# A change to a kernel

A Trainium2 kernel in raw Bass. Each change is traced through the code before it is run; then its result is given, and at the end why.

## The inputs

From the reference program:

~~~python
kernel_name = 'mk_adj_resnorm_d2_adj_r2_b72ab8'
_drawn_inputs = setup_inputs
def setup_inputs(seed: int=0):
    np.random.seed(seed)
    _w = jnp.asarray
    def _rec_inputs():
        import jax
        import jax.numpy as jnp
        _gk = jax.random.key(seed)
        x = -0.0002928 + 1 * jax.random.normal(jax.random.fold_in(_gk, 1), (128, 128, 256), jnp.float32)
        _a = jax.random.bernoulli(jax.random.fold_in(_gk, 2), 0.0625, (128, 128, 128))
        _a = jnp.logical_or(_a, jnp.swapaxes(_a, -1, -2))
        _a = jnp.logical_or(_a, jnp.eye(128, dtype=bool))
        _af = _a.astype(jnp.float32)
        _af = _af * jax.random.uniform(jax.random.fold_in(_gk, 3), (128, 128, 128), jnp.float32, 0.05, 1)
        adj = _af
        return (x, adj)
    x, adj = _rec_inputs()
    def _L0_gnn_setup():
        import jax, jax.numpy as jnp
        import numpy as np
        B, N, DIN, DOUT, K = (4, 1024, 256, 256, 3)
        key = jax.random.key(seed)
        ks = jax.random.split(key, 8)
        X = jax.random.normal(ks[0], (B, N, DIN), dtype=jnp.float32)
        A = jax.random.uniform(ks[1], (B, N, N), dtype=jnp.float32)
        Wv = jax.random.normal(ks[2], (DIN, DOUT), dtype=jnp.float32) * 0.02
        bv = jax.random.normal(ks[3], (DOUT,), dtype=jnp.float32) * 0.02
        aw = jax.random.normal(ks[4], (2 * DOUT, 1), dtype=jnp.float32) * 0.05
        ab = jax.random.normal(ks[5], (1,), dtype=jnp.float32) * 0.05
        Wk = jax.random.normal(ks[6], (K, DIN, DOUT), dtype=jnp.float32) * 0.02
        bk = jax.random.normal(ks[7], (K, DOUT), dtype=jnp.float32) * 0.02
        return {'X': X, 'A': A, 'Wv': Wv, 'bv': bv, 'aw': aw, 'ab': ab, 'Wk': Wk, 'bk': bk}
    _L0_gnn_all = _L0_gnn_setup()
    _L0_gnn_in = {k: v for k, v in _L0_gnn_all.items() if k in ('Wv', 'bv', 'aw', 'ab', 'Wk', 'bk')}
    del _L0_gnn_all
    def _L1_gnn_setup():
        import jax, jax.numpy as jnp
        import numpy as np
        EPS = 1e-06
        key = jax.random.key(seed)
        k1, k2, k3 = jax.random.split(key, 3)
        B, N, F, O = (8, 2048, 256, 256)
        x = jax.random.normal(k1, (B, N, F), dtype=jnp.float32)
        adj = jax.random.uniform(k2, (B, N, N), dtype=jnp.float32)
        W = jax.random.normal(k3, (O, 2 * F), dtype=jnp.float32) * (1.0 / np.sqrt(2 * F))
        return {'x': x, 'adj': adj, 'W': W}
    _L1_gnn_all = _L1_gnn_setup()
    _L1_gnn_in = {k: v for k, v in _L1_gnn_all.items() if k in ('W',)}
    del _L1_gnn_all
    return {'x': x, 'adj': adj, 'L0_gnn_Wv': _L0_gnn_in['Wv'], 'L0_gnn_bv': _L0_gnn_in['bv'], 'L0_gnn_aw': _L0_gnn_in['aw'], 'L0_gnn_ab': _L0_gnn_in['ab'], 'L0_gnn_Wk': _L0_gnn_in['Wk'], 'L0_gnn_bk': _L0_gnn_in['bk'], 'L1_gnn_W': _L1_gnn_in['W']}
def setup_inputs(seed=0):
    import zlib
    import numpy as np
    out = dict(_drawn_inputs(seed))
    spreads = {}
    factors = {'L0_gnn_Wv': 4.412, 'L0_gnn_bv': 23.531, 'L0_gnn_aw': 4.499}
    for name, (base, spread) in spreads.items():
        noise = np.random.default_rng([zlib.crc32(name.encode()), seed]).standard_normal(out[name].shape)
        drawn = base * np.exp(spread * noise) if base else spread * noise
        out[name] = jnp.asarray(drawn.astype(out[name].dtype))
    for name, factor in factors.items():
        out[name] = (out[name] * factor).astype(out[name].dtype)
    return out
~~~

## The kernel

This version passes the check below.

~~~python
from contextlib import ExitStack
import concourse.bass as bass
from concourse import mybir
ALU = mybir.AluOpType
ACT = mybir.ActivationFunctionType
F32 = mybir.dt.float32
F32R = mybir.dt.float32r
P = 128
D = 256
C = D // P
GP = 2
LEAK = 0.2
LN_EPS = 1e-5
ROW_EPS = 1e-12
DEG_EPS = 1e-6
def wait_count(eng, sem, count):
    if not (isinstance(count, int) and count <= 0):
        eng.wait_ge(sem, count)
def graph_layers_kernel(nc, xt, adj, x, adjt, wk, wvt, aw, bv, ab, bk, w1, out):
    NP = xt.shape[0]
    LEAD, LAG = 3, 4
    LOOP0 = 6
    LOOP1 = NP - LEAD - (NP - LEAD) % 2
    def there(r):
        return not isinstance(r, int) or 0 <= r < NP
    def steps(eng, step):
        for p in range(-LEAD, LOOP0):
            step(p, p % 2)
        with eng.Fori(LOOP0, LOOP1, 2) as i:
            step(i, 0)
            step(i + 1, 1)
        for p in range(LOOP1, NP + LAG):
            step(p, p % 2)
    def dma_count(r, k):
        return (r - k) * 8 + 16
    with ExitStack() as ctx:
        def sb(name, shape, dt=F32):
            return ctx.enter_context(nc.sbuf_tensor(name, shape, dt))
        def psum(name, shape):
            return ctx.enter_context(nc.psum_tensor(name, shape, F32))
        def sem(name):
            return ctx.enter_context(nc.semaphore(name))
        def sem2(name):
            return [sem(f"{name}_0"), sem(f"{name}_1")]
        ps_m = psum("ps_m", [P, GP, 512])
        ps_z = psum("ps_z", [P, GP, 512])
        ps_q = psum("ps_q", [P, GP, 512])
        ps_x = psum("ps_x", [P, GP, C, P])
        ps_u = psum("ps_u", [P, 2, GP, P])
        ident = sb("ident", [P, P])
        ones = sb("ones", [P, P])
        ones_r = sb("ones_r", [P, P], F32R)
        half = sb("half", [P, GP])
        wk_raw = sb("wk_raw", [P, C, 3 * D])
        w1_raw = sb("w1_raw", [P, C, 2 * D])
        w01_hi = sb("w01_hi", [P, C, 2 * D], F32R)
        w01_lo = sb("w01_lo", [P, C, 2 * D], F32R)
        w2s_hi = sb("w2s_hi", [P, C, D + 2], F32R)
        w2s_lo = sb("w2s_lo", [P, C, D + 2], F32R)
        w1_hi = sb("w1_hi", [P, C, 2 * D], F32R)
        w1_lo = sb("w1_lo", [P, C, 2 * D], F32R)
        wvt_sb = sb("wvt_sb", [P, C, D])
        aw_sb = sb("aw_sb", [P, C, 2])
        bv_sb = sb("bv_sb", [P, C])
        ws = sb("ws", [P, C, 2])
        cprod = sb("cprod", [P, 4])
        chalf = sb("chalf", [P, 1])
        bk_raw = sb("bk_raw", [P, D])
        bias_r = sb("bias_r", [P, D], F32R)
        bias_t = sb("bias_t", [P, D], F32R)
        xt_raw = sb("xt_raw", [P, 2, GP * C * P])
        adj_sb = sb("adj_sb", [P, 2, GP * P])
        x_sb = sb("x_sb", [P, 2, GP * D])
        adjt_raw = sb("adjt_raw", [P, 2, GP * P])
        xt_hi = sb("xt_hi", [P, 2, GP * C * P], F32R)
        xt_lo = sb("xt_lo", [P, 2, GP * C * P], F32R)
        xw2_hi = sb("xw2_hi", [P, 2, GP, D], F32R)
        xw2_lo = sb("xw2_lo", [P, 2, GP, D], F32R)
        score = sb("score", [P, GP, 2])
        e_sum = sb("e_sum", [P, GP, P])
        e_leaky = sb("e_leaky", [P, GP * P])
        e_exp = sb("e_exp", [P, GP, P])
        alpha = sb("alpha", [P, GP, P])
        rowsum = sb("rowsum", [P, GP])
        rowinv = sb("rowinv", [P, GP])
        trans = sb("trans", [P, GP, P])
        tt_hi = sb("tt_hi", [P, GP, P], F32R)
        tt_lo = sb("tt_lo", [P, GP, P], F32R)
        z_hi = sb("z_hi", [P, GP, D], F32R)
        z_lo = sb("z_lo", [P, GP, D], F32R)
        y1 = sb("y1", [P, GP, D])
        bn6 = sb("bn6", [P, GP, 6])
        mv = sb("mv", [P, GP, 2])
        var1 = sb("var1", [P, GP])
        rstd1 = sb("rstd1", [P, GP])
        x1 = sb("x1", [P, 2, GP, D])
        x1t_hi = sb("x1t_hi", [P, GP, C, P], F32R)
        x1t_lo = sb("x1t_lo", [P, GP, C, P], F32R)
        adjt_hi = sb("adjt_hi", [P, 2, GP * P], F32R)
        adjt_lo = sb("adjt_lo", [P, 2, GP * P], F32R)
        self_sb = sb("self_sb", [P, GP, D])
        q_hi = sb("q_hi", [P, GP, D + 2], F32R)
        q_lo = sb("q_lo", [P, GP, D], F32R)
        deg = sb("deg", [P, GP])
        deginv = sb("deginv", [P, GP])
        o_sum = sb("o_sum", [P, GP, D])
        y2 = sb("y2", [P, 2, GP, D])
        sum2 = sb("sum2", [P, 2, GP])
        nmean2 = sb("nmean2", [P, 2, GP])
        sq_out = sb("sq_out", [P, GP, D])
        sq2 = sb("sq2", [P, 2, GP])
        var2 = sb("var2", [P, 2, GP])
        rstd2 = sb("rstd2", [P, 2, GP])
        shift2 = sb("shift2", [P, 2, GP])
        out_sb = sb("out_sb", [P, 2, GP, D])
        s_sw = sem("score_weights_loaded")
        s_w2_in, s_w01_in, s_w1_in = sem("w2_loaded"), sem("w01_loaded"), sem("w1_loaded")
        s_zero = sem("bias_rows_zeroed")
        s_bk = sem("bias_rows_loaded")
        s_fill = sem("ident_filled")
        s_id = sem("ident_ready")
        s_const = sem("consts_ready")
        s_ws = sem("score_weights_in_psum")
        s_ab = sem("ab_loaded")
        s_cp = sem("score_const_products")
        s_cs = sem("score_const_in_psum")
        s_dset = sem("dve_setup_chain")
        s_w2s = sem("w2_and_score_weights_split")
        s_w01 = sem("w01_and_biases_split")
        s_w1 = sem("w1_split")
        s_w01_hi, s_w1_hi = sem("w01_hi_ready"), sem("w1_hi_ready")
        s_chalf = sem("score_const_ready")
        xt_in, adj_in, x_in, adjt_in = sem2("xt_in"), sem2("adj_in"), sem2("x_in"), sem2("adjt_in")
        stored = sem2("out_stored")
        s_xt_hi, s_xt_lo, s_xt_used = sem("xt_hi_ready"), sem("xt_lo_ready"), sem("xt_used")
        s_xw2 = sem2("xw2_in_psum")
        s_xw2_hi, s_xw2_lo = sem2("xw2_hi_ready"), sem2("xw2_lo_ready")
        s_score = sem("score_ready")
        s_u = sem("src_score_in_psum")
        s_esum, s_leaky, s_exp = sem("e_sum_ready"), sem("e_leaky_ready"), sem("e_exp_ready")
        s_alpha, s_rowinv, s_trans = sem("alpha_ready"), sem("rowinv_ready"), sem("trans_ready")
        s_tt, s_tt_hi, s_tt_lo = sem("tt_in_psum"), sem("tt_hi_ready"), sem("tt_lo_ready")
        s_z, s_z_hi, s_z_lo = sem2("z_in_psum"), sem2("z_hi_ready"), sem2("z_lo_ready")
        s_h = sem2("h_in_psum")
        s_y1 = sem2("y1_ready")
        s_bn, s_mv, s_var1 = sem2("y1_stats"), sem2("mv_ready"), sem("var1_ready")
        s_rstd1 = sem("rstd1_ready")
        s_x1 = sem2("x1_ready")
        s_x1t, s_x1t_hi, s_x1t_lo = sem("x1t_in_psum"), sem("x1t_hi_ready"), sem("x1t_lo_ready")
        s_adjt_hi, s_adjt_lo = sem("adjt_hi_ready"), sem("adjt_lo_ready")
        s_pq, s_q_hi, s_q_lo, s_self = sem2("x1w_in_psum"), sem2("q_hi_ready"), sem2("q_lo_ready"), sem2("self_ready")
        s_agg = sem2("agg_in_psum")
        s_deg, s_deginv = sem("deg_ready"), sem("deginv_ready")
        s_o = sem2("o_sum_ready")
        s_y2, s_nmean2, s_sq2, s_var2 = sem2("y2_ready"), sem("nmean2_ready"), sem2("sq2_ready"), sem("var2_ready")
        s_rstd2, s_shift2, s_out = sem("rstd2_ready"), sem("shift2_ready"), sem("out_ready")
        block = ctx.enter_context(nc.Block())
        @block.sync
        def _(sp):
            def load_xt(r, k):
                wait_count(sp, s_xt_hi, r - 1)
                wait_count(sp, s_xt_lo, r - 1)
                sp.dma_start(xt_raw[:, k, :], xt[r]).then_inc(xt_in[k], 16)
            def load_adj(r, k):
                wait_count(sp, s_alpha, r - 1)
                sp.dma_start(adj_sb[:, k, :], adj[r]).then_inc(adj_in[k], 16)
            def load_x(r, k):
                wait_count(sp, s_y1[1], r - 1)
                sp.dma_start(x_sb[:, k, :], x[r]).then_inc(x_in[k], 16)
            def load_adjt(r, k):
                wait_count(sp, s_adjt_hi, r - 1)
                wait_count(sp, s_adjt_lo, r - 1)
                sp.dma_start(adjt_raw[:, k, :], adjt[r]).then_inc(adjt_in[k], 16)
            def store(r, k):
                sp.wait_ge(s_out, r + 1)
                sp.dma_start(out[r], out_sb[:, k, :, :].rearrange("p g d -> p (g d)")).then_inc(stored[k], 16)
            def step(p, k):
                if there(p - 4):
                    store(p - 4, k)
                if isinstance(p, int) and p == -1:
                    sp.dma_start(w1_raw[:], w1).then_inc(s_w1_in, 16)
                if there(p + 3):
                    load_xt(p + 3, 1 - k)
                if there(p + 2):
                    load_adj(p + 2, k)
                if there(p):
                    load_adjt(p, k)
                if there(p + 1):
                    load_x(p + 1, 1 - k)
            steps(sp, step)
            for k in range(2):
                sp.wait_ge(stored[k], 16 * ((NP + 1 - k) // 2))
        @block.tensor
        def _(pe):
            pe.wait_ge(s_sw, 48)
            for c in range(C):
                for k in range(C):
                    mm = nc.tensor.matmul(ps_m[:, 0, 2 * c:2 * c + 2], wvt_sb[:, k, c * P:(c + 1) * P],
                                          aw_sb[:, k, :], start=(k == 0), stop=(k == C - 1))
            mm.then_inc(s_ws, 1)
            pe.wait_ge(s_const, 1)
            pe.wait_ge(s_ab, 16)
            pe.wait_ge(s_cp, 1)
            nc.tensor.matmul(ps_m[:, 1, 0:3], ones[:, :], cprod[:, 0:3], start=True, stop=True).then_inc(s_cs, 1)
            pe.wait_ge(s_w2s, 1)
            pe.wait_ge(s_id, 1)
            def halves(acc, st_hi, st_lo, mv_hi, mv_lo, start, stop, wide=None):
                nc.tensor.matmul(acc(mv_hi), st_hi, mv_hi, start=start, stop=False, skip_group_check=True)
                nc.tensor.matmul(acc(mv_lo), st_hi, mv_lo, start=False, stop=False, skip_group_check=True)
                return nc.tensor.matmul(acc(mv_hi), st_lo, mv_hi, start=False, stop=stop, skip_group_check=True)
            def project2(r, k):
                pe.wait_ge(s_xt_hi, r + 1)
                pe.wait_ge(s_xt_lo, r + 1)
                for g in range(GP):
                    wait_count(pe, s_xw2_lo[g], r)
                    for c in range(C):
                        cols = slice((g * C + c) * P, (g * C + c + 1) * P)
                        mm = halves(lambda m: ps_m[:, g, 0:m.shape[-1]], xt_hi[:, k, cols], xt_lo[:, k, cols],
                                    w2s_hi[:, c, :], w2s_lo[:, c, :], c == 0, c == C - 1)
                    mm.then_inc(s_xw2[g], 1)
            def project01(r, k, g):
                wait_count(pe, s_y1[g], r)
                for c in range(C):
                    cols = slice((g * C + c) * P, (g * C + c + 1) * P)
                    mm = halves(lambda m: ps_z[:, g, 0:m.shape[-1]], xt_hi[:, k, cols], xt_lo[:, k, cols],
                                w01_hi[:, c, :], w01_lo[:, c, :], c == 0, False)
                if g == GP - 1:
                    mm.then_inc(s_xt_used, 1)
            def spread_source(r):
                pe.wait_ge(s_score, r + 1)
                wait_count(pe, s_tt_lo, r)
                for g in range(GP):
                    mm = nc.tensor.transpose(ps_u[:, 0, g, :], score[:, g, 0:1].to_broadcast([P, P]), ident[:, :])
                mm.then_inc(s_u, 1)
            def transpose_t(r):
                pe.wait_ge(s_trans, r + 1)
                for g in range(GP):
                    mm = nc.tensor.transpose(ps_u[:, 1, g, :], trans[:, g, :], ident[:, :])
                mm.then_inc(s_tt, 1)
            def hop1(r, k):
                pe.wait_ge(s_tt_hi, r + 1)
                pe.wait_ge(s_tt_lo, r + 1)
                for g in range(GP):
                    pe.wait_ge(s_xw2_hi[g], r + 1)
                    pe.wait_ge(s_xw2_lo[g], r + 1)
                    halves(lambda m: ps_z[:, g, D:2 * D], tt_hi[:, g, :], tt_lo[:, g, :],
                           xw2_hi[:, k, g, :], xw2_lo[:, k, g, :], False, False).then_inc(s_z[g], 1)
            def hop2(r):
                for g in range(GP):
                    pe.wait_ge(s_z_hi[g], r + 1)
                    pe.wait_ge(s_z_lo[g], r + 1)
                    nc.tensor.matmul(ps_z[:, g, 0:D], ones_r[:, :], bias_r[:, :], start=False, stop=False,
                                     skip_group_check=True)
                    halves(lambda m: ps_z[:, g, 0:D], tt_hi[:, g, :], tt_lo[:, g, :],
                           z_hi[:, g, :], z_lo[:, g, :], False, True).then_inc(s_h[g], 1)
            def transpose_x1(r, k):
                wait_count(pe, s_x1t_lo, r)
                for g in range(GP):
                    pe.wait_ge(s_x1[g], r + 1)
                    for c in range(C):
                        mm = nc.tensor.transpose(ps_x[:, g, c, :], x1[:, k, g, c * P:(c + 1) * P], ident[:, :])
                mm.then_inc(s_x1t, 1)
            def project_x1(r, g):
                pe.wait_ge(s_x1t_hi, r + 1)
                wait_count(pe, s_o[g], r)
                for c in range(C):
                    nc.tensor.matmul(ps_q[:, g, :], x1t_hi[:, g, c, :], w1_hi[:, c, :], start=(c == 0),
                                     stop=False, skip_group_check=True)
                    nc.tensor.matmul(ps_q[:, g, :], x1t_hi[:, g, c, :], w1_lo[:, c, :], start=False,
                                     stop=False, skip_group_check=True)
                pe.wait_ge(s_x1t_lo, r + 1)
                for c in range(C):
                    mm = nc.tensor.matmul(ps_q[:, g, :], x1t_lo[:, g, c, :], w1_hi[:, c, :], start=False,
                                          stop=(c == C - 1), skip_group_check=True)
                mm.then_inc(s_pq[g], 1)
            def aggregate(r, k):
                pe.wait_ge(s_adjt_hi, r + 1)
                pe.wait_ge(s_adjt_lo, r + 1)
                for g in range(GP):
                    pe.wait_ge(s_self[g], r + 1)
                    pe.wait_ge(s_q_hi[g], r + 1)
                    pe.wait_ge(s_q_lo[g], r + 1)
                    cols = slice(g * P, (g + 1) * P)
                    halves(lambda m: ps_q[:, g, 0:m.shape[-1]], adjt_hi[:, k, cols], adjt_lo[:, k, cols],
                           q_hi[:, g, :], q_lo[:, g, :], True, True).then_inc(s_agg[g], 1)
            def step(p, k):
                if there(p + 1):
                    project2(p + 1, 1 - k)
                if there(p):
                    if isinstance(p, int) and p == 0:
                        pe.wait_ge(s_w01, 1)
                    project01(p, k, 0)
                if there(p - 2):
                    aggregate(p - 2, k)
                if there(p):
                    transpose_t(p)
                    project01(p, k, 1)
                if there(p - 1):
                    transpose_x1(p - 1, 1 - k)
                if there(p):
                    hop1(p, k)
                if there(p + 1):
                    spread_source(p + 1)
                if isinstance(p, int) and p == 1:
                    pe.wait_ge(s_w1, 1)
                if there(p - 1):
                    project_x1(p - 1, 0)
                if there(p):
                    hop2(p)
                if there(p - 1):
                    project_x1(p - 1, 1)
            steps(pe, step)
        @block.scalar
        def _(act):
            def copy_score(r):
                act.wait_ge(s_xw2[0], r + 1)
                act.wait_ge(s_xw2[1], r + 1)
                wait_count(act, s_u, r)
                nc.scalar.activation(score[:, :, :], ps_m[:, :, D:D + 2], ACT.Identity,
                                     bias=chalf[:, 0:1]).then_inc(s_score, 1)
            def split_xw2(r, k, g):
                wait_count(act, s_z[g], r - 1)
                nc.scalar.activation(xw2_hi[:, k, g, :], ps_m[:, g, 0:D], ACT.Copy).then_inc(s_xw2_hi[g], 1)
            def split_tt(r):
                act.wait_ge(s_tt, r + 1)
                wait_count(act, s_h[1], r)
                nc.scalar.activation(tt_hi[:, :, :], ps_u[:, 1, :, :], ACT.Copy).then_inc(s_tt_hi, 1)
            def split_adjt(r, k):
                act.wait_ge(adjt_in[k], dma_count(r, k))
                wait_count(act, s_agg[1], r - 1)
                nc.scalar.activation(adjt_hi[:, k, :], adjt_raw[:, k, :], ACT.Copy).then_inc(s_adjt_hi, 1)
            def split_x1t(r):
                act.wait_ge(s_x1t, r + 1)
                wait_count(act, s_pq[1], r)
                nc.scalar.activation(x1t_hi[:, :, :, :], ps_x[:, :, :, :], ACT.Copy).then_inc(s_x1t_hi, 1)
            def add_scores(r):
                act.wait_ge(s_u, r + 1)
                act.wait_ge(s_score, r + 1)
                wait_count(act, s_leaky, r)
                for g in range(GP):
                    a = nc.scalar.activation(e_sum[:, g, :], ps_u[:, 0, g, :], ACT.Identity,
                                             bias=score[:, g, 1:2])
                a.then_inc(s_esum, 1)
            def split_z(r, g):
                act.wait_ge(s_z[g], r + 1)
                wait_count(act, s_h[g], r)
                nc.scalar.activation(z_hi[:, g, :], ps_z[:, g, D:2 * D], ACT.Copy).then_inc(s_z_hi[g], 1)
            def square_y2(r, k):
                act.wait_ge(s_nmean2, r + 1)
                wait_count(act, s_var2, r - 1)
                for g in range(GP):
                    wait_count(act, s_sq2[g], r)
                    nc.scalar.activation(sq_out[:, g, :], y2[:, k, g, :], ACT.Square, bias=nmean2[:, k, g:g + 1],
                                         accum_out=sq2[:, k, g:g + 1]).then_inc(s_sq2[g], 1)
            def split_xt(r, k):
                act.wait_ge(xt_in[k], dma_count(r, k))
                wait_count(act, s_xt_used, r - 1)
                nc.scalar.activation(xt_hi[:, k, :], xt_raw[:, k, :], ACT.Copy).then_inc(s_xt_hi, 1)
            def exponential(r):
                act.wait_ge(s_leaky, r + 1)
                wait_count(act, s_alpha, r)
                nc.scalar.activation(e_exp[:, :, :], e_leaky[:, :].rearrange("p (g n) -> p g n", g=GP),
                                     ACT.Exp).then_inc(s_exp, 1)
            def split_q(r, g):
                act.wait_ge(s_pq[g], r + 1)
                wait_count(act, s_o[g], r)
                nc.scalar.activation(self_sb[:, g, :], ps_q[:, g, 0:D], ACT.Copy).then_inc(s_self[g], 1)
                wait_count(act, s_agg[g], r)
                nc.scalar.activation(q_hi[:, g, 0:D], ps_q[:, g, D:2 * D], ACT.Copy).then_inc(s_q_hi[g], 1)
            def scale_rows(r):
                act.wait_ge(s_rowinv, r + 1)
                wait_count(act, s_tt, r)
                for g in range(GP):
                    a = nc.scalar.activation(trans[:, g, :], alpha[:, g, :], ACT.Copy, scale=rowinv[:, g:g + 1])
                a.then_inc(s_trans, 1)
            act.dma_start(wvt_sb[:], wvt).then_inc(s_sw, 16)
            act.dma_start(aw_sb[:], aw).then_inc(s_sw, 16)
            act.dma_start(bv_sb[:], bv).then_inc(s_sw, 16)
            act.dma_start(wk_raw[:, :, 2 * D:3 * D], wk[:, :, 2 * D:3 * D]).then_inc(s_w2_in, 16)
            act.dma_start(wk_raw[:, :, 0:2 * D], wk[:, :, 0:2 * D]).then_inc(s_w01_in, 16)
            act.wait_ge(s_w01_in, 16)
            nc.scalar.activation(w01_hi[:, :, :], wk_raw[:, :, 0:2 * D], ACT.Copy).then_inc(s_w01_hi, 1)
            act.wait_ge(s_chalf, 1)
            def step(p, k):
                if there(p - 2):
                    split_q(p - 2, 1)
                if there(p + 1):
                    copy_score(p + 1)
                    split_xw2(p + 1, 1 - k, 0)
                    split_xw2(p + 1, 1 - k, 1)
                if there(p):
                    split_tt(p)
                if there(p - 1):
                    split_adjt(p - 1, 1 - k)
                if there(p - 3):
                    square_y2(p - 3, 1 - k)
                if there(p - 1):
                    split_x1t(p - 1)
                if there(p):
                    split_z(p, 0)
                    split_z(p, 1)
                if there(p + 1):
                    add_scores(p + 1)
                if there(p + 2):
                    split_xt(p + 2, k)
                if isinstance(p, int) and p == -1:
                    act.wait_ge(s_w1_in, 16)
                    nc.scalar.activation(w1_hi[:, :, :], w1_raw[:, :, :], ACT.Copy).then_inc(s_w1_hi, 1)
                if there(p + 1):
                    exponential(p + 1)
                if there(p - 1):
                    split_q(p - 1, 0)
                if there(p + 1):
                    scale_rows(p + 1)
            steps(act, step)
        @block.gpsimd
        def _(pool):
            nc.gpsimd.memset(cprod[:], 0.0).then_inc(s_zero, 1)
            nc.gpsimd.memset(bk_raw[:], 0.0).then_inc(s_zero, 1)
            pool.wait_ge(s_zero, 2)
            pool.dma_start(cprod[0:1, 2:3], ab).then_inc(s_ab, 16)
            pool.dma_start(bk_raw[0:3, :], bk).then_inc(s_bk, 16)
            pool.dma_start(bk_raw[32:35, :], bk).then_inc(s_bk, 16)
            nc.gpsimd.memset(ident[:], 0.0).then_inc(s_fill, 1)
            nc.gpsimd.memset(half[:], -0.5).then_inc(s_fill, 1)
            pool.wait_ge(s_fill, 2)
            nc.gpsimd.affine_select(out=ident[:], in_=ident[:], compare_op=ALU.not_equal, fill=1.0, base=0,
                                    pattern=[[-1, P]], channel_multiplier=1).then_inc(s_id, 1)
            def rstd_of_y1(r):
                pool.wait_ge(s_var1, r + 1)
                wait_count(pool, s_x1[1], r)
                nc.gpsimd.tensor_tensor(rstd1[:, :], var1[:, :], half[:, :], ALU.pow).then_inc(s_rstd1, 1)
            def split_adjt(r, k):
                pool.wait_ge(s_adjt_hi, r + 1)
                wait_count(pool, s_agg[1], r - 1)
                nc.gpsimd.tensor_tensor(adjt_lo[:, k, :], adjt_raw[:, k, :], adjt_hi[:, k, :].bitcast(F32),
                                        ALU.subtract).then_inc(s_adjt_lo, 1)
            def y2_scale_ready(r, k):
                wait_count(pool, stored[k], dma_count(r - 2, k))
                pool.wait_ge(s_shift2, r + 1)
            def normalise_y2(r, k):
                for g in range(GP):
                    t = nc.gpsimd.tensor_scalar(out_sb[:, k, g, :], y2[:, k, g, :], rstd2[:, k, g:g + 1],
                                                shift2[:, k, g:g + 1], ALU.mult, ALU.add)
                t.then_inc(s_out, 1)
            def split_xt(r, k):
                pool.wait_ge(s_xt_hi, r + 1)
                wait_count(pool, s_xt_used, r - 1)
                nc.gpsimd.tensor_tensor(xt_lo[:, k, :], xt_raw[:, k, :], xt_hi[:, k, :].bitcast(F32),
                                        ALU.subtract).then_inc(s_xt_lo, 1)
            def rstd_of_y2(r, k):
                pool.wait_ge(s_var2, r + 1)
                nc.gpsimd.tensor_tensor(rstd2[:, k, :], var2[:, k, :], half[:, :], ALU.pow).then_inc(s_rstd2, 1)
                pool.wait_ge(s_rstd2, r + 1)
                nc.gpsimd.tensor_tensor(shift2[:, k, :], rstd2[:, k, :], nmean2[:, k, :],
                                        ALU.mult).then_inc(s_shift2, 1)
            def step(p, k):
                if there(p - 1):
                    rstd_of_y1(p - 1)
                    split_adjt(p - 1, 1 - k)
                if there(p - 3):
                    rstd_of_y2(p - 3, 1 - k)
                    y2_scale_ready(p - 3, 1 - k)
                if there(p + 2):
                    split_xt(p + 2, k)
                if there(p - 3):
                    normalise_y2(p - 3, 1 - k)
            steps(pool, step)
        @block.vector
        def _(dve):
            links = [0]
            def link(ins):
                links[0] += 1
                ins.then_inc(s_dset, 1)
                dve.wait_ge(s_dset, links[0])
            nc.vector.memset(ones[:], 1.0).then_inc(s_const, 1)
            dve.wait_ge(s_const, 1)
            link(nc.vector.tensor_copy(ones_r[:], ones[:]))
            for g in range(GP):
                link(nc.vector.tensor_copy(q_hi[:, g, D:D + 2], ones[:, 0:2]))
            dve.wait_ge(s_sw, 48)
            dve.wait_ge(s_zero, 2)
            link(nc.vector.tensor_tensor(cprod[:, 0:C], aw_sb[:, :, 0], aw_sb[:, :, 1], ALU.add))
            nc.vector.tensor_tensor(cprod[:, 0:C], cprod[:, 0:C], bv_sb[:, :], ALU.mult).then_inc(s_cp, 1)
            dve.wait_ge(s_w2_in, 16)
            w2 = wk_raw[:, :, 2 * D:3 * D]
            link(nc.vector.tensor_copy(w2s_hi[:, :, 0:D], w2))
            nc.vector.tensor_tensor(w2s_lo[:, :, 0:D], w2, w2s_hi[:, :, 0:D].bitcast(F32), ALU.subtract)
            dve.wait_ge(s_ws, 1)
            link(nc.vector.tensor_copy(ws[:, :, :], ps_m[:, 0, 0:2 * C].rearrange("p (c s) -> p c s", c=C)))
            link(nc.vector.tensor_copy(w2s_hi[:, :, D:D + 2], ws[:, :, :]))
            nc.vector.tensor_tensor(w2s_lo[:, :, D:D + 2], ws[:, :, :],
                                    w2s_hi[:, :, D:D + 2].bitcast(F32), ALU.subtract).then_inc(s_w2s, 1)
            dve.wait_ge(s_cs, 1)
            link(nc.vector.reduce_sum(chalf[:, :], ps_m[:, 1, 0:3], axis=mybir.AxisListType.X))
            nc.vector.tensor_scalar(chalf[:, :], chalf[:, :], 0.5, None, ALU.mult).then_inc(s_chalf, 1)
            dve.wait_ge(s_bk, 32)
            link(nc.vector.tensor_copy(bias_t[:, :], bk_raw[:, :]))
            link(nc.vector.tensor_tensor(bias_r[:, :], bk_raw[:, :], bias_t[:, :].bitcast(F32), ALU.subtract))
            link(nc.vector.tensor_copy(bias_r[0:32, :], bk_raw[0:32, :]))
            dve.wait_ge(s_w01_hi, 1)
            nc.vector.tensor_tensor(w01_lo[:, :, :], wk_raw[:, :, 0:2 * D], w01_hi[:, :, :].bitcast(F32),
                                    ALU.subtract).then_inc(s_w01, 1)
            def residual1(r, k):
                dve.wait_ge(x_in[k], dma_count(r, k))
                for g in range(GP):
                    dve.wait_ge(s_h[g], r + 1)
                    nc.vector.scalar_tensor_tensor(out=y1[:, g, :], in0=ps_z[:, g, 0:D], scalar=0.0,
                                                   in1=x_sb[:, k, g * D:(g + 1) * D], op0=ALU.max,
                                                   op1=ALU.add).then_inc(s_y1[g], 1)
            def statistics1(r):
                for g in range(GP):
                    dve.wait_ge(s_y1[g], r + 1)
                    nc.vector.bn_stats(bn6[:, g, :], y1[:, g, :]).then_inc(s_bn[g], 1)
            def stats1_written(r):
                dve.wait_ge(s_bn[0], r + 1)
                dve.wait_ge(s_bn[1], r + 1)
            def moments1(r):
                for g in range(GP):
                    nc.vector.bn_aggr(mv[:, g, :], bn6[:, g, :]).then_inc(s_mv[g], 1)
                dve.wait_ge(s_mv[0], r + 1)
                dve.wait_ge(s_mv[1], r + 1)
                wait_count(dve, s_rstd1, r)
                nc.vector.tensor_scalar(var1[:, :], mv[:, :, 1], LN_EPS, None, ALU.add).then_inc(s_var1, 1)
            def split_xw2(r, k, g):
                dve.wait_ge(s_score, r + 1)
                dve.wait_ge(s_xw2_hi[g], r + 1)
                wait_count(dve, s_z[g], r - 1)
                nc.vector.tensor_tensor(xw2_lo[:, k, g, :], ps_m[:, g, 0:D], xw2_hi[:, k, g, :].bitcast(F32),
                                        ALU.subtract).then_inc(s_xw2_lo[g], 1)
            def split_tt(r):
                dve.wait_ge(s_tt_hi, r + 1)
                wait_count(dve, s_h[1], r)
                nc.vector.tensor_tensor(tt_lo[:, :, :], ps_u[:, 1, :, :], tt_hi[:, :, :].bitcast(F32),
                                        ALU.subtract).then_inc(s_tt_lo, 1)
            def normalise_y1(r, k):
                dve.wait_ge(s_rstd1, r + 1)
                wait_count(dve, s_x1t, r - 1)
                for g in range(GP):
                    nc.vector.tensor_scalar(x1[:, k, g, :], y1[:, g, :], mv[:, g, 0:1], rstd1[:, g:g + 1],
                                            ALU.subtract, ALU.mult).then_inc(s_x1[g], 1)
            def degree(r):
                dve.wait_ge(s_agg[0], r + 1)
                dve.wait_ge(s_agg[1], r + 1)
                nc.vector.tensor_scalar(deg[:, :], ps_q[:, :, D], DEG_EPS, None, ALU.max).then_inc(s_deg, 1)
            def degree_inverse(r):
                dve.wait_ge(s_deg, r + 1)
                nc.vector.reciprocal(deginv[:, :], deg[:, :]).then_inc(s_deginv, 1)
            def add_aggregate(r):
                dve.wait_ge(s_deginv, r + 1)
                for g in range(GP):
                    dve.wait_ge(s_self[g], r + 1)
                    nc.vector.scalar_tensor_tensor(out=o_sum[:, g, :], in0=ps_q[:, g, 0:D],
                                                   scalar=deginv[:, g:g + 1], in1=self_sb[:, g, :],
                                                   op0=ALU.mult, op1=ALU.add).then_inc(s_o[g], 1)
            def residual2(r, k):
                wait_count(dve, s_out, r - 1)
                wait_count(dve, s_sq2[1], r - 1)
                for g in range(GP):
                    dve.wait_ge(s_o[g], r + 1)
                    nc.vector.scalar_tensor_tensor(out=y2[:, k, g, :], in0=o_sum[:, g, :], scalar=0.0,
                                                   in1=x1[:, k, g, :], op0=ALU.max, op1=ALU.add,
                                                   accum_out=sum2[:, k, g:g + 1]).then_inc(s_y2[g], 1)
            def mean2(r, k):
                dve.wait_ge(s_y2[0], r + 1)
                dve.wait_ge(s_y2[1], r + 1)
                wait_count(dve, s_shift2, r - 1)
                nc.vector.tensor_scalar(nmean2[:, k, :], sum2[:, k, :], -1.0 / D, None,
                                        ALU.mult).then_inc(s_nmean2, 1)
            def split_x1t(r):
                dve.wait_ge(s_x1t_hi, r + 1)
                wait_count(dve, s_pq[1], r)
                nc.vector.tensor_tensor(x1t_lo[:, :, :, :], ps_x[:, :, :, :], x1t_hi[:, :, :, :].bitcast(F32),
                                        ALU.subtract).then_inc(s_x1t_lo, 1)
            def leaky(r):
                dve.wait_ge(s_esum, r + 1)
                wait_count(dve, s_exp, r)
                e = e_sum[:, :, :].rearrange("p g n -> p (g n)")
                nc.vector.scalar_tensor_tensor(out=e_leaky[:, :], in0=e, scalar=LEAK, in1=e, op0=ALU.mult,
                                               op1=ALU.max).then_inc(s_leaky, 1)
            def split_z(r, g):
                dve.wait_ge(s_z_hi[g], r + 1)
                wait_count(dve, s_h[g], r)
                nc.vector.tensor_tensor(z_lo[:, g, :], ps_z[:, g, D:2 * D], z_hi[:, g, :].bitcast(F32),
                                        ALU.subtract).then_inc(s_z_lo[g], 1)
            def weigh(r, k):
                dve.wait_ge(adj_in[k], dma_count(r, k))
                dve.wait_ge(s_exp, r + 1)
                wait_count(dve, s_trans, r)
                for g in range(GP):
                    a = nc.vector.tensor_tensor_reduce(alpha[:, g, :], adj_sb[:, k, g * P:(g + 1) * P],
                                                       e_exp[:, g, :], 1.0, ROW_EPS, ALU.mult, ALU.add,
                                                       rowsum[:, g:g + 1])
                a.then_inc(s_alpha, 1)
                dve.wait_ge(s_alpha, r + 1)
                nc.vector.reciprocal(rowinv[:, :], rowsum[:, :]).then_inc(s_rowinv, 1)
            def variance2(r, k):
                dve.wait_ge(s_sq2[0], r + 1)
                dve.wait_ge(s_sq2[1], r + 1)
                wait_count(dve, s_rstd2, r - 1)
                nc.vector.tensor_scalar(var2[:, k, :], sq2[:, k, :], 1.0 / D, LN_EPS, ALU.mult,
                                        ALU.add).then_inc(s_var2, 1)
            def split_q(r, g):
                dve.wait_ge(s_q_hi[g], r + 1)
                wait_count(dve, s_agg[g], r)
                nc.vector.tensor_tensor(q_lo[:, g, :], ps_q[:, g, D:2 * D], q_hi[:, g, 0:D].bitcast(F32),
                                        ALU.subtract).then_inc(s_q_lo[g], 1)
            def step(p, k):
                if there(p - 1):
                    statistics1(p - 1)
                    stats1_written(p - 1)
                if there(p - 2):
                    split_q(p - 2, 1)
                if there(p - 1):
                    moments1(p - 1)
                if there(p + 1):
                    split_xw2(p + 1, 1 - k, 0)
                    split_xw2(p + 1, 1 - k, 1)
                if isinstance(p, int) and p == 0:
                    dve.wait_ge(s_w1_hi, 1)
                    nc.vector.tensor_tensor(w1_lo[:, :, :], w1_raw[:, :, :], w1_hi[:, :, :].bitcast(F32),
                                            ALU.subtract).then_inc(s_w1, 1)
                if there(p - 1):
                    normalise_y1(p - 1, 1 - k)
                if there(p - 2):
                    degree(p - 2)
                if there(p):
                    split_tt(p)
                if there(p - 2):
                    degree_inverse(p - 2)
                if there(p - 3):
                    variance2(p - 3, 1 - k)
                if there(p - 2):
                    add_aggregate(p - 2)
                if there(p - 1):
                    split_x1t(p - 1)
                if there(p):
                    split_z(p, 0)
                    split_z(p, 1)
                if there(p + 1):
                    leaky(p + 1)
                if there(p - 2):
                    residual2(p - 2, k)
                if there(p + 1):
                    weigh(p + 1, 1 - k)
                if there(p - 2):
                    mean2(p - 2, k)
                if there(p):
                    residual1(p, k)
                if there(p - 1):
                    split_q(p - 1, 0)
            steps(dve, step)
def kernel(x, adj, L0_gnn_Wv, L0_gnn_bv, L0_gnn_aw, L0_gnn_ab, L0_gnn_Wk, L0_gnn_bk, L1_gnn_W):
    import numpy as np
    import concourse.bacc as bacc
    from concourse.bass_utils import run_bass_kernel_spmd
    x, adj = np.asarray(x), np.asarray(adj)
    Wv, bv, aw, ab = (np.asarray(a) for a in (L0_gnn_Wv, L0_gnn_bv, L0_gnn_aw, L0_gnn_ab))
    Wk, bk, W1 = np.asarray(L0_gnn_Wk), np.asarray(L0_gnn_bk), np.asarray(L1_gnn_W)
    B = x.shape[0]
    NP = B // GP
    def rows(a):
        return a.reshape(C, P, -1).transpose(1, 0, 2)
    arrays = {
        "in_xt": x.reshape(NP, GP, P, C, P).transpose(0, 4, 1, 3, 2).reshape(NP, P, GP * C * P),
        "in_adj": adj.reshape(NP, GP, P, P).transpose(0, 2, 1, 3).reshape(NP, P, GP * P),
        "in_x": x.reshape(NP, GP, P, D).transpose(0, 2, 1, 3).reshape(NP, P, GP * D),
        "in_adjt": adj.reshape(NP, GP, P, P).transpose(0, 3, 1, 2).reshape(NP, P, GP * P),
        "in_wk": rows(Wk.transpose(1, 0, 2).reshape(D, 3 * D)),
        "in_wvt": rows(Wv.T),
        "in_aw": rows(aw.reshape(2, D).T),
        "in_bv": bv.reshape(C, P).T,
        "in_ab": ab.reshape(1, 1),
        "in_bk": bk,
        "in_w1": rows(W1.reshape(D, 2, D).transpose(2, 1, 0).reshape(D, 2 * D)),
    }
    arrays = {n: np.ascontiguousarray(a) for n, a in arrays.items()}
    nc = bacc.Bacc("TRN2", target_bir_lowering=False, num_devices=1)
    args = [nc.dram_tensor(n, a.shape, mybir.dt.from_np(a.dtype), kind="ExternalInput").ap()
            for n, a in arrays.items()]
    args.append(nc.dram_tensor("out_y", (NP, P, GP * D), F32, kind="ExternalOutput").ap())
    graph_layers_kernel(nc, *args)
    got = run_bass_kernel_spmd(nc, [arrays], core_ids=[0]).results[0]["out_y"]
    return got.reshape(NP, P, GP, D).transpose(0, 2, 1, 3).reshape(B, P, D)
~~~

## The check

Each version is built for the chip and then run in the instruction-level simulator with its race detector on. The run must end, and the outputs must be finite and agree with the reference within bounds. A version can fail by a data race, a semaphore race, a deadlock, NaN or inf, wrong values, a read of memory that it has not written, or a refusal by the build. The simulator fills memory that was never written with NaN and refuses most reads of bytes that still belong to an earlier tile.

## Change 1, to the kernel above

~~~diff
--- before.py
+++ after.py
@@ -157,6 +157,7 @@
         block = ctx.enter_context(nc.Block())
         @block.sync
         def _(sp):
+            sp.dma_start(wk_raw[:, :, 2 * D:3 * D], wk[:, :, 2 * D:3 * D]).then_inc(s_w2_in, 16)
             def load_xt(r, k):
                 wait_count(sp, s_xt_hi, r - 1)
                 wait_count(sp, s_xt_lo, r - 1)
@@ -376,12 +377,15 @@
             act.dma_start(wvt_sb[:], wvt).then_inc(s_sw, 16)
             act.dma_start(aw_sb[:], aw).then_inc(s_sw, 16)
             act.dma_start(bv_sb[:], bv).then_inc(s_sw, 16)
-            act.dma_start(wk_raw[:, :, 2 * D:3 * D], wk[:, :, 2 * D:3 * D]).then_inc(s_w2_in, 16)
             act.dma_start(wk_raw[:, :, 0:2 * D], wk[:, :, 0:2 * D]).then_inc(s_w01_in, 16)
-            act.wait_ge(s_w01_in, 16)
-            nc.scalar.activation(w01_hi[:, :, :], wk_raw[:, :, 0:2 * D], ACT.Copy).then_inc(s_w01_hi, 1)
-            act.wait_ge(s_chalf, 1)
             def step(p, k):
+                filling = isinstance(p, int) and p < 0
+                if filling and there(p + 2):
+                    split_xt(p + 2, k)
+                if filling and p == -1:
+                    act.wait_ge(s_w01_in, 16)
+                    nc.scalar.activation(w01_hi[:, :, :], wk_raw[:, :, 0:2 * D], ACT.Copy).then_inc(s_w01_hi, 1)
+                    act.wait_ge(s_chalf, 1)
                 if there(p - 2):
                     split_q(p - 2, 1)
                 if there(p + 1):
@@ -401,9 +405,9 @@
                     split_z(p, 1)
                 if there(p + 1):
                     add_scores(p + 1)
-                if there(p + 2):
+                if not filling and there(p + 2):
                     split_xt(p + 2, k)
-                if isinstance(p, int) and p == -1:
+                if filling and p == -1:
                     act.wait_ge(s_w1_in, 16)
                     nc.scalar.activation(w1_hi[:, :, :], w1_raw[:, :, :], ACT.Copy).then_inc(s_w1_hi, 1)
                 if there(p + 1):
@@ -628,12 +632,12 @@
                     split_tt(p)
                 if there(p - 2):
                     degree_inverse(p - 2)
+                if there(p - 2):
+                    add_aggregate(p - 2)
+                if there(p - 1):
+                    split_x1t(p - 1)
                 if there(p - 3):
                     variance2(p - 3, 1 - k)
-                if there(p - 2):
-                    add_aggregate(p - 2)
-                if there(p - 1):
-                    split_x1t(p - 1)
                 if there(p):
                     split_z(p, 0)
                     split_z(p, 1)
~~~

### Trace

1. The hunks, in order.
 - Sync: the load of `wk_raw[:, :, 2 * D:3 * D]`, incrementing `s_w2_in` by 16, becomes the first instruction of the sync queue.
 - Scalar setup: that load leaves, and so do `act.wait_ge(s_w01_in, 16)`, the activation into `w01_hi`, and `act.wait_ge(s_chalf, 1)`.
 - Scalar `step`: for p < 0, `split_xt(p + 2, k)` runs first. At p = -1 the three removed setup lines follow it. Touched: `xt_hi`, `s_xt_hi`, `w01_hi`, `s_w01_hi`, `s_chalf`.
 - Scalar `step`, later: the old `split_xt` place is kept for p >= 0, and the `w1_hi` condition is reworded.
 - Vector `step`: `variance2(p - 3)` moves below `add_aggregate(p - 2)` and `split_x1t(p - 1)`. Touched: `sq2`, `var2`, `s_var2`.

2. Sync load. `s_w2_in` has one producer of 16 and one wait, `dve.wait_ge(s_w2_in, 16)`. The other `wk_raw` load writes columns 0 to 511, and this one writes 512 to 767. The bytes are disjoint and the DMA waits for nothing. The vector engine reads `w2` only after the full 16, which the Trainium skill's DMA page gives as the point where all data has landed. Closed.

3. Which `split_xt` calls run early? Steps start at p = -3.
 - p = -3: r = -1, so `there` is false.
 - p = -2: k = 0, r = 0, waits `xt_in[0] >= 16`, writes `xt_hi[:, 0, :]`, and `s_xt_hi` becomes 1.
 - p = -1: k = 1, r = 1, waits `xt_in[1] >= 1*8 - 1*8 + 16 = 16`, writes `xt_hi[:, 1, :]`, and `s_xt_hi` becomes 2.
 - p = 0: `filling` is false, so r = 2 runs at the old place.
 Every r runs once and in order. Slots and counts agree.

4. Can the early calls deadlock? Sync issues `load_xt(0, 0)` at p = -3 and `load_xt(1, 1)` at p = -2, both with counts at or below 0. At p = -1 it issues the `w1_raw` load, then `load_xt(2, 0)` waits for `s_xt_hi >= 1` and `s_xt_lo >= 1`. The first comes from scalar p = -2. The second comes from pool p = -2, which waits only for `s_xt_hi >= 1`. Scalar then waits for `s_w01_in`, produced by its own DMA, and for `s_chalf`. On the vector engine `s_chalf` precedes `dve.wait_ge(s_w01_hi, 1)`, and `w01_hi` is issued before the `s_chalf` wait. No cycle here.

5. The `s_chalf` wait has moved. Does its own consumer still follow it? `copy_score(0)` at p = -1 reads `chalf[:, 0:1]`, and the wait is earlier in that same step. Neither `split_xt` call reads `chalf`. The direct use closes.

6. Did that wait also protect something indirectly? `chalf` is derived from PSUM: PE setup writes `nc.tensor.matmul(ps_m[:, 1, 0:3], ...).then_inc(s_cs, 1)`, and the vector engine later reads it with `nc.vector.reduce_sum(chalf[:, :], ps_m[:, 1, 0:3], ...)`. The next writer of `ps_m[:, 1]` is `project2(0, 0)` with g = 1, writing columns 0 to 257 of that bank. The waits on PE before it are:
 - `s_w2s >= 1`: incremented by the `w2s_lo` subtract, which precedes `dve.wait_ge(s_cs, 1)` and the reduction in the vector stream.
 - `s_id >= 1`: incremented by the pool's `affine_select`, unrelated.
 - `s_xt_hi >= 1`: incremented by scalar `split_xt(0)`.
 - `s_xt_lo >= 1`: incremented by pool `split_xt(0)`, which depends on `s_xt_hi >= 1` and the pool's own setup.
 - `wait_count(pe, s_xw2_lo[1], 0)`: emits nothing.

7. Before the change, scalar passed `act.wait_ge(s_chalf, 1)` ahead of every `split_xt`, so `s_xt_hi >= 1` implied that the reduction had finished. After it, `split_xt(0)` runs at p = -2 and the wait runs at p = -1. `s_xt_hi = 1` depends only on `xt_in[0] = 16`, that is, on a DMA. The edge from the reduction to `project2(0)` g = 1 is gone.

8. Does another path restore it? The reduction's completion goes to `s_dset`, on which only the vector engine waits, and then to `s_chalf`, on which only scalar waits. Scalar's increments after that wait begin with `s_score`. PE first waits on `s_score` in `spread_source(0)`, after `project2(0)`. Pool waits on nothing from the vector engine before `s_xt_lo`. No path exists, so PE may write `ps_m[:, 1, 0:258]` while the vector engine still reads columns 0 to 2.

9. Does bank 0 have the same fault? The `ws` copy reads `ps_m[:, 0, 0:4]` and is linked before the increment of `s_w2s`, for which PE waits. Bank 0 is safe; only bank 1 is exposed. The six matmuls of g = 0 run first and may give the reduction time to finish, but elapsed time is not a semaphore. The Trainium skill's PSUM page names a TensorE write against a VectorE read in one bank and quadrant as a collision, and an overwrite would also corrupt `chalf`.

10. Vector hunk: can `variance2` late cause a cycle? At step p, `split_x1t(p-1)` waits for scalar's `s_x1t_hi`. Scalar's `square_y2(p-3)` before it waits for `s_var2 >= p-4`, given by `variance2(p-5)`. Pool produces `rstd1(p-1)` before it waits for `s_var2 >= p-2`, so `x1`, its transpose and `x1t_hi` do not need the moved call. With p = 10, the waits are `s_var2 >= 6` on scalar and 8 on pool; the first is met in step 8. No cycle.

11. Do the moved lines lose an implied order? `add_aggregate` keeps its own waits on `s_deginv` and `s_self[g]`, and `split_x1t` keeps `s_x1t_hi` and `s_pq[1]`. `residual2(p-2)` and `mean2(p-2)` still follow `variance2(p-3)`, whose waits on both `s_sq2` semaphores cover the older g = 0 square reads. `var2[:, k]` is guarded by `s_rstd2 >= r-1`. This hunk closes.

12. `w1_hi` keeps its place at p = -1 with `s_w1_in`, loaded by sync before its first blocking wait. No increment is duplicated anywhere, and no semaphore race shows.

13. Weighing: the one fault is the lost order between `reduce_sum` on `ps_m[:, 1, 0:3]` and `project2(0)` g = 1 writing that bank. The missing edge is independent of the schedule, so a race detector working by ordering should report it at start-up, even where timing leaves the values right. The forecast is a data race.

Verdict before the run: it fails with a data race (chance of passing: 7 in 100).

### Result

The version failed with a data race.

~~~text
PsumBankConflict: PSUM bank conflict (core 0): PE WRITE(ps_m) and the earlier DVE READ(ps_m) both use PSUM bank 1, partitions 0-31, and nothing orders them: the earlier instruction is DVE instruction #12 and engine PE is only synchronized with DVE instructions through #11.
Prior Instruction I-2409 : DVE TensorReduce wait:S[score_const_in_psum]>=1 out=[dt.float32@chalf_set:[[1, 128], [1, 1]]] in=[dt.float32@ps_m_set+512:[[1024, 128], [1, 3]]] op=AluOpType.add axis=AxisListType.X  update:S[dve_setup_chain]++1
Current Instruction I-272 :  PE Matmult out=[dt.float32@ps_m_set+512:[[1024, 128], [1, 258]]] in=[dt.float32r@w2s_hi_set:[[516, 128], [1, 258]], dt.float32r@xt_hi_set+256:[[1024, 128], [1, 128]]] start_tensor_calc=True stop_tensor_calc=False tile_size=(128, 128) tile_position=(0, 0) 
~~~

## Trying a fix

Steps 6 to 8 found this fault: DVE instruction #12 is their `reduce_sum`, and the 258-column PE Matmult on bank 1 is `project2(0)` at g = 1. PE is ordered only through #11. PE itself must wait for `s_chalf`, which leaves the early `split_xt` in place.

~~~diff
--- before.py
+++ after.py
@@ -205,4 +205,5 @@
             nc.tensor.matmul(ps_m[:, 1, 0:3], ones[:, :], cprod[:, 0:3], start=True, stop=True).then_inc(s_cs, 1)
             pe.wait_ge(s_w2s, 1)
+            pe.wait_ge(s_chalf, 1)
             pe.wait_ge(s_id, 1)
             def halves(acc, st_hi, st_lo, mv_hi, mv_lo, start, stop, wide=None):
~~~

`s_chalf` is incremented by a vector instruction that follows the link wait on the reduction, so bank 1 is read before any `project2`. The count is 1, with one producer. That producer needs only `s_cs` and older setup, all ahead of the new wait on PE, so no cycle arises. Bank 0 stays under `s_w2s`, and `project01` under `s_w01`. The remaining risk is a second lost order in the moved `variance2`, whose waits look complete. Chance of passing: 93 in 100.

The patched version passed the check.

The run confirms that `pe.wait_ge(s_chalf, 1)` cures the fault and that no deadlock or second race follows in the simulator; the patched version was not run on a chip. The wait stands before all of `project2(0)`, so the g = 0 matmuls on bank 0 lose their possible overlap with the reduction and the 0.5 scaling. By the code, a wait inside `project2` before g = 1, at r = 0 only, would keep it; that placement was not run. The rest of the change stays.

## Why change 1 failed

The deciding rule is in the message and on the Trainium skill's PSUM page: two engines on one bank and quadrant need an order. In the passing kernel `act.wait_ge(s_chalf, 1)` preceded every scalar `split_xt`, and that gave it. The page says the hardware does not arbitrate and that colliding reads mostly return wrong data, so on a chip `chalf` could come out wrong when the accesses overlap.

The trace in hindsight. Steps 6 to 8 decided it: they found the read, the waits that PE has before the bank 1 write, and the order once carried by `s_xt_hi`. The patched version keeps the sync load, the early `split_xt` and the moved `variance2`, and its run ended, so the deadlock doubts of steps 4 and 10 are settled in the simulator for these lines together. No second fault was named.

To carry over. When a wait moves later on an engine's queue, list the increments that used to follow it and check whether another engine relied on one of them, directly or through a further engine, to know that an earlier access had finished before it touched the same bytes or, in PSUM, the same bank and quadrant.
